# A change to a kernel

A Trainium2 kernel in raw Bass for eight cores. Each change is traced through the code before it is run; then its result is given, and at the end why.

## The inputs

From the reference program:

~~~python
kernel_name = 'mk_recurrent_d1_jaxref_1024_9c03bb'
def setup_inputs(seed: int = 0):
    np.random.seed(seed)
    _w = jnp.asarray
    def _L0_attn_setup():
        import jax, jax.numpy as jnp
        import numpy as np
        EMBED_DIM = 1024
        NUM_HEADS = 16
        HEAD_DIM = EMBED_DIM // NUM_HEADS
        BATCH = 2
        SEQ = 2048
        key = jax.random.key(seed)
        ks = jax.random.split(key, 9)
        f16 = jnp.float16
        def w(k):
            return (jax.random.normal(k, (EMBED_DIM, EMBED_DIM), dtype=jnp.float32) * 0.02).astype(f16)
        def b(k):
            return (jax.random.normal(k, (EMBED_DIM,), dtype=jnp.float32) * 0.02).astype(f16)
        hidden = (jax.random.normal(ks[0], (BATCH, SEQ, EMBED_DIM), dtype=jnp.float32) * 0.5).astype(f16)
        return {'hidden_states': hidden, 'wq': w(ks[1]), 'bq': b(ks[2]), 'wk': w(ks[3]), 'bk': b(ks[4]), 'wv': w(ks[5]), 'bv': b(ks[6]), 'wo': w(ks[7]), 'bo': b(ks[8])}
    _L0_attn_in = _L0_attn_setup()
    def _L0_ffn_setup():
        import jax, jax.numpy as jnp
        import numpy as np
        R = 64
        key = jax.random.key(seed)
        k1, k2, k3 = jax.random.split(key, 3)
        B, S, D_IN, D_OUT = (8, 4096, 1024, 1024)
        x = jax.random.normal(k1, (B, S, D_IN), dtype=jnp.float32)
        weight = jax.random.normal(k2, (D_OUT, D_IN), dtype=jnp.float32) * (1.0 / np.sqrt(D_IN))
        disha = jax.random.normal(k3, (R, D_OUT), dtype=jnp.float32) * 0.01
        return {'x': x, 'weight': weight, 'disha': disha}
    _L0_ffn_in = _L0_ffn_setup()
    _d = {
        "L0_attn_hidden_states": _L0_attn_in["hidden_states"],
        "L0_attn_wq": _L0_attn_in["wq"],
        "L0_attn_bq": _L0_attn_in["bq"],
        "L0_attn_wk": _L0_attn_in["wk"],
        "L0_attn_bk": _L0_attn_in["bk"],
        "L0_attn_wv": _L0_attn_in["wv"],
        "L0_attn_bv": _L0_attn_in["bv"],
        "L0_attn_wo": _L0_attn_in["wo"],
        "L0_attn_bo": _L0_attn_in["bo"],
        "L0_ffn_weight": _L0_ffn_in["weight"],
        "L0_ffn_disha": _L0_ffn_in["disha"],
    }
    _x0 = _d["L0_attn_hidden_states"]
    _d["L0_attn_hidden_states"] = jax.random.normal(jax.random.fold_in(jax.random.key(seed), 1), (8, 2048, 1024), dtype=_x0.dtype)
    del _x0
    return _d
~~~

## The kernel

This version passes the check below.

~~~python
import numpy as np
import concourse.bass as bass
import concourse.mybir as mybir
from concourse.bass_utils import run_bass_kernel_spmd
from contextlib import ExitStack
F32 = mybir.dt.float32
F16 = mybir.dt.float16
AF = mybir.ActivationFunctionType
ALU = mybir.AluOpType
T, E, H, D = 2048, 1024, 16, 64
NP = 128
NTT = T // NP
ECH = E // NP
NTC = 4
NPAIR = H // 2
MM_US = 0.2155
EXP_SET = "natural_log_exp_and_others"
def batches():
    out, u = [], 0
    for tc in range(NTC):
        for p in range(NPAIR):
            for sc in range(0, 4 * tc + 4, 2):
                out.append((tc, p, [(u + i, sc + i, max(0, sc + i - 4 * tc) * NP) for i in range(2)]))
                u += 2
    return out
def fillers(tc):
    n = 4 * tc
    K = [[("K", t, p), ("Q", t, p)] for t in (tc, tc + 1) for p in range(NPAIR)]
    v0, v1 = ([("V", tt, h) for tt in range(n, n + 4)] for h in range(2))
    if tc == 3:
        return (K[2] + K[3] + v1[:2] + K[4] + K[5] + K[6] + K[7] + v1[2:] +
                [("O", tt, h) for tt in range(12) for h in range(2)])
    if tc == 0:
        q = [K[1], K[2], K[3] + v1[:1], K[4] + v1[1:2], K[5] + v1[2:], K[6], K[7], K[8] + K[9]]
    else:
        q = [v0, K[2] + K[3][:1], K[3][1:] + v1[:1], K[4] + v1[1:2], K[5] + v1[2:], K[6], K[7], K[8] + K[9]]
    if tc == 2:
        for i in range(4):
            q[3 + i] = q[3 + i] + [("V", 12 + i, 0)]
    for i in range(4):
        q[i].insert(0, ("LN", n + 4 + i))
        q[i + 1].insert(0, ("T", n + 4 + i))
    for i in range(1, 4):
        q[i][:2] = [q[i][1], q[i][0]]
    for i in range(16):
        if i // 2 == 4 * tc + (i // 2) % 4:
            q[(4 if tc == 0 else 0) + i // 2 % 4].append(("WEFF", i))
    return sum(q, [])
QUOTA = [[23] * NPAIR, [25] * NPAIR, [29] * NPAIR, [56, 56, 26, 37, 37, 37, 36, 35]]
BEHIND = 6
AHEAD = 12
MARGIN = 0.15
GATES = {(1, 5): (0, 1, 2), (1, 7): (3, 4, 5), (2, 2): (6, 7, 8), (2, 7): (9, 10, 11), (3, 1): (12, 13, 14, 15)}
NEVER = float("inf")
def schedule():
    order, tiles = [], []
    bs = batches()
    def whole(kind, *which):
        n = len(tiles)
        tiles.append((kind,) + which)
        order.append(("T", n) + which if kind == "T" else ("MM", n, 0, ECH))
        order.append(("EV", n) + tiles[n])
        if kind == "Q":
            order.append(("WQK", 3))
    order += [("LNS", 0), ("LNR", 0), ("LNA", 0), ("LNS", 1), ("LNR", 1), ("LNS", 2), ("LNR", 2)]
    for tt in range(4):
        whole("T", tt)
        if tt < 3:
            order.append(("LNA", tt + 1))
        if tt == 0:
            order += [("LNS", 3), ("LNR", 3)]
        if tt > 0:
            whole("V", tt - 1, 0)
    whole("V", 3, 0)
    order += [("XL", 4), ("XL", 5), ("WL", 0), ("WL", 1)]
    whole("K", 0, 0)
    whole("Q", 0, 0)
    done = {("tile", len(tiles) - 1): 0.0, ("ev", len(tiles) - 2): 0.5, ("ev", len(tiles) - 1): 1.1,
            ("XL", 4): 4.0, ("XL", 5): 5.0, ("WL", 0): 8.0, ("WL", 1): 9.0, ("WQK", 1): 0.0, ("WQK", 2): 0.0,
            ("WQK", 3): 4.0}
    for n, x in enumerate(tiles):
        done[x] = 0.0 if x[0] != "Q" else 1.1
    for tt in range(4):
        done["LNA", tt] = done["LNS", tt] = done["T-", tt] = 0.0
    free = {"PE": 0.0, "ACT": 0.0, "DVE": 0.0, "POOL": 0.0}
    clock = [0.0]
    def there(what, after=0.0):
        return done.get(what, NEVER) + after <= clock[0]
    def take(engine, us, what, *token):
        free[engine] = clock[0] + us
        done[what] = clock[0] + us
        if token:
            order.append(token)
    unit_batch = {u: b for b, x in enumerate(bs) for u, _, _ in x[2]}
    unit_info = {u: (x[0], x[1], sc, off) for x in bs for u, sc, off in x[2]}
    units = len(unit_info)
    s_next, v_next, e_next, m_next = [0], [0], [0], [0]
    sums, evictions, rests, weff, norms, stores, reloads = [], [], [], [], [], [], []
    loads = []
    queue, cur, given, target = [], [None, 0], [0], [0.0]
    burst, silu = [], [None]
    left = {}
    gates_left = []
    residuals = [(tt, h) for tt in range(12, 16) for h in range(2)]
    last_residual = [0.0]
    masked = [u for u in range(units) if unit_info[u][2] >= 4 * unit_info[u][0]]
    def o_index(tt, h):
        return 2 * tt + h
    def fill_ready():
        n = len(tiles)
        if cur[0] is not None:
            return True
        if not there(("ev", n - 2), 0.3):
            return False
        src = burst if burst and burst[0] == "now" else None
        if src:
            return len(src) > 1 and there(("WEFF", 15), 0.3)
        while queue and queue[0][0] in ("LN", "WEFF"):
            w = queue.pop(0)
            (norms if w[0] == "LN" else weff).append(w[1])
        for j in range(min(3, len(queue))):
            w = queue[j]
            if w[0] in ("LN", "WEFF"):
                break
            ok = (there(("LNA", w[1]), 0.2) if w[0] == "T" else
                  there(("T", w[1]), 0.2) if w[0] == "V" else
                  there(("T", 4 * w[1] + 3), 0.2) and there(("WQK", 8 * w[1] + w[2])) if w[0] in "KQ" else
                  there(("NRM", w[1] // 4 * 8 + 7), 0.3) and there(("WO",)))
            if ok:
                if j and w[0] != "O":
                    queue.insert(0, queue.pop(j))
                    return True
                if not j:
                    return True
        return False
    def fill():
        if cur[0] is None:
            now_burst = burst and burst[0] == "now"
            w = burst.pop(1) if now_burst else queue.pop(0)
            cur[0], cur[1] = len(tiles), 0
            tiles.append(w)
            if w[0] == "T":
                take("PE", 0.62, ("tile", cur[0]), "T", cur[0], w[1])
                done["T-", w[1]] = done["tile", cur[0]]
                evictions.append(cur[0])
                given[0] += 2
                cur[0] = None
                return
        n, a = cur
        take("PE", MM_US, ("mm",), "MM", n, a, a + 1)
        cur[1] = a + 1
        if tiles[n][0] != "G":
            given[0] += 1
        if cur[1] == ECH:
            done["tile", n] = free["PE"]
            evictions.append(n)
            cur[0] = None
            w = tiles[n]
            if w[0] == "Q" and 8 * w[1] + w[2] + 3 < 32:
                order.append(("WQK", 8 * w[1] + w[2] + 3))
                done["WQK", 8 * w[1] + w[2] + 3] = clock[0] + 4.5
            if burst and burst[0] == "now" and len(burst) == 1:
                burst.clear()
            elif burst and burst[0] == "soon" and (w[0] != "G"):
                burst[1] -= 1
    def tensor():
        if burst and burst[0] == "soon" and cur[0] is None and burst[1] <= 0 and not any(
                w == ("V", 14, 1) and burst[2][0] == 12 for w in queue):
            burst[:] = ["now"] + [("G", tt, h) for tt in burst[2] for h in range(2)]
        if burst:
            if fill_ready():
                fill()
            return
        b = s_next[0]
        ready = False
        if b < len(bs):
            tc, p, us = bs[b]
            ready = there(("K", tc, p), 0.3) and there(("Q", tc, p), 0.3) and b - v_next[0] < 3
            if b:
                u = us[0][0]
                ready = ready and there(("E", u - 2), 0.15) and there(("E", u - 1), MARGIN - (512 - us[0][2]) / 2400)
        late = given[0] < target[0] - BEHIND and (queue or cur[0] is not None)
        can = fill_ready()
        if ready and not (late and can):
            tc, p, us = bs[b]
            t = clock[0] + 0.1
            for u, sc, off in us:
                t += (512 - off) / 2400
                done["S", u] = t
            take("PE", t + 0.1 - clock[0], ("S-", b), "S", b)
            s_next[0] += 1
            mine = [x for x in bs if x[:2] == (tc, p)]
            act = [sum(0.22 + 2 * (512 - off) * 0.83e-3 for _, _, off in x[2]) for x in mine]
            target[0] += QUOTA[tc][p] * act[us[0][1] // 2] / sum(act)
            if tc == 3 and p == 0 and us[0][1] == 0:
                order.extend([("XR", 0), ("XR", 1)])
                done["XR", 0] = done["XR", 1] = clock[0] + 4.0
            if us[0][1] == 0:
                queue.extend(left.pop(tc, []))
            return
        b = v_next[0]
        if b < min(s_next[0], len(bs) - 2):
            tc, p, us = bs[b]
            ok = True
            for u, sc, off in us:
                ok = ok and there(("mask", u) if sc >= 4 * tc else ("E", u), 0.2) and there(("V", sc, p // 4), 0.3)
            if us[0][1] == 0 and b:
                ok = ok and there(("NRM", 8 * tc + p - 1), 0.3)
            if ok:
                take("PE", sum(2 * (512 - off) for _, _, off in us) / 2400, ("PV", b), "PV", b)
                v_next[0] += 1
                if us[1][1] == 4 * tc + 3:
                    sums.append(8 * tc + p)
                    done["sums", 8 * tc + p] = free["PE"]
                    if (tc, p) in GATES:
                        burst[:] = ["soon", 1 + (cur[0] is not None), GATES[tc, p]]
                        gates_left[:] = [("G", tt, h) for tt in GATES[tc, p] for h in range(2)]
                return
        if can and given[0] < target[0] + AHEAD:
            fill()
    def scalar():
        if silu[0] == "on":
            if evictions and tiles[evictions[0]][0] == "G" and there(("tile", evictions[0]), 0.2):
                n = evictions.pop(0)
                take("ACT", 0.62, ("ev", n), "EV", n, *tiles[n])
                done[tiles[n]] = free["ACT"]
                gates_left.remove(tiles[n])
                if not gates_left:
                    take("ACT", 0.62 + 1.35, ("exp",), "EXP")
                    silu[0] = None
                    if tiles[n][1] == 15:
                        order.append(("WO",))
                        done["WO",] = clock[0] + 11.0
            return
        for tt in norms[:1]:
            if there(("LNS", tt), 0.1) and ("LNR", tt) not in done:
                take("ACT", 0.6, ("LNR", tt), "LNR", tt)
                return
        u = e_next[0]
        if u < units and there(("S", u), 0.15) and (u < 6 or there(("PV", unit_batch[u - 6]), 0.1)):
            take("ACT", 0.22 + 2 * (512 - unit_info[u][3]) * 0.83e-3, ("E", u), "E", unit_batch[u], u % 2)
            e_next[0] += 1
            return
        if burst and gates_left and e_next[0] == 2 * s_next[0]:
            take("ACT", 1.35, ("silu",), "SILU")
            silu[0] = "on"
    def vector():
        if evictions and tiles[evictions[0]][0] != "G" and there(("tile", evictions[0]), 0.27):
            n = evictions[0]
            w = tiles[n]
            ok = True
            if w[0] == "O":
                m = o_index(w[1], w[2])
                ok = m < 4 or there(("ST", m - 4))
            if w[:2] == ("Q", 2):
                ok = there(("WEFF", 15))
            if ok:
                evictions.pop(0)
                take("DVE", 0.77 if w[0] in "KQ" else 0.71, ("ev", n), "EV", n, *w)
                done[w] = free["DVE"]
                if w == ("Q", 3, 7):
                    order.append(("XF",))
                    done["XF",] = clock[0] + 8.0
                if w == ("V", NTT - 1, 1):
                    order.append(("BO",))
                if w[0] == "O":
                    rests.append((n, w[1], w[2]))
                return
        if sums and there(("sums", sums[0]), 0.27):
            k = sums[0]
            for us, piece in ((1.5, "NRA"), (1.2, "NRB"), (1.45, "NRM")):
                if (piece, k) not in done:
                    take("DVE", us, (piece, k), piece, k)
                    break
            if ("NRM", k) in done:
                sums.pop(0)
            return
        soon = min([done.get(("tile", n), NEVER) + 0.27 for n in evictions[:1]] +
                   [done.get(("sums", k), NEVER) + 0.27 for k in sums[:1]] + [NEVER])
        def room(us):
            return not clock[0] < soon < clock[0] + 0.6 * us
        if norms:
            tt = norms[0]
            if ("LNS", tt) not in done:
                if there(("XL", tt)) and there(("LNA", tt - 2)) and room(1.7):
                    take("DVE", 1.75, ("LNS", tt), "LNS", tt)
                    return
            elif there(("LNR", tt), 0.1) and there(("T-", tt - 1), 0.27) and room(0.65):
                take("DVE", 0.65, ("LNA", tt), "LNA", tt)
                norms.pop(0)
                if tt + 2 < NTT:
                    loads.append(tt + 2)
                return
        if rests:
            n, tt, h = rests[0]
            if there(("XR", tt)) and room(1.55):
                rests.pop(0)
                take("DVE", 1.6, ("OM", n), "OM", n, tt, h)
                stores.append((n, tt, h))
                return
        if weff and there(("WL", weff[0])) and room(0.68):
            i = weff.pop(0)
            take("DVE", 0.7, ("WEFF", i), "WEFF", i)
            if i + 2 < 2 * ECH:
                reloads.append(i + 2)
    def gpsimd():
        if m_next[0] < len(masked):
            u = masked[m_next[0]]
            if there(("E", u), 0.1):
                take("POOL", 0.72, ("mask", u))
                m_next[0] += 1
                return
        open_masks = m_next[0] < len(masked) and masked[m_next[0]] < 2 * s_next[0]
        if residuals and there(("XF",)) and there(("G", 15, 1), 0.1) and not open_masks:
            m = 8 - len(residuals)
            if clock[0] - last_residual[0] > 8.0 and (m < 2 or there(("O", 3, 1))) and (m < 6 or there(("O", 7, 1))):
                take("POOL", 3.0, ("XB", m), "XB", *residuals.pop(0))
                last_residual[0] = clock[0]
    def sync():
        for tt in [tt for tt in loads if there(("LNA", tt - 2), 0.1)]:
            loads.remove(tt)
            order.append(("XL", tt))
            done["XL", tt] = clock[0] + 3.5
        for i in [i for i in reloads if there(("WEFF", i - 2), 0.1)]:
            reloads.remove(i)
            order.append(("WL", i))
            done["WL", i] = clock[0] + 4.0
        for n, tt, h in [x for x in stores if there(("OM", x[0]), 0.1)]:
            stores.remove((n, tt, h))
            order.append(("ST", tt, h))
            done["ST", o_index(tt, h)] = clock[0] + 2.5
            if h == 1 and tt + 2 < 12:
                order.append(("XR", tt + 2))
                done["XR", tt + 2] = clock[0] + 3.5
    for tc in range(NTC):
        left[tc] = fillers(tc)
    while (s_next[0] < len(bs) or v_next[0] < len(bs) - 2 or e_next[0] < units or queue or cur[0] is not None or
           evictions or sums or rests or stores or residuals or m_next[0] < len(masked)):
        for engine, step in (("ACT", scalar), ("DVE", vector), ("POOL", gpsimd), ("PE", tensor)):
            if free[engine] <= clock[0]:
                step()
        sync()
        clock[0] += 0.02
        assert clock[0] < 2000, (s_next, v_next, e_next, queue[:3], cur, evictions, sums, burst, silu)
    last = [len(tiles) + i for i in range(8)]
    tiles += [("O", tt, h) for tt in range(12, 16) for h in range(2)]
    order.append(("PV", len(bs) - 2))
    for n in last[:2]:
        order.append(("MM", n, 0, ECH - 1))
    order += [("PV", len(bs) - 1)]
    for n in last[2:4]:
        order.append(("MM", n, 0, ECH - 1))
    order += [("NRA", 31), ("NRB", 31), ("NRM", 31)]
    for n in last[:4]:
        order.append(("MM", n, ECH - 1, ECH))
    for i, n in enumerate(last):
        if i >= 4:
            order.append(("MM", n, 0, ECH))
        order.append(("EV", n) + tiles[n])
        order.append(("ST",) + tiles[n][1:])
    schedule.us = clock[0]
    return order, tiles
def build_program():
    nc = bass.Bass("TRN2", target_bir_lowering=False)
    x_d = nc.dram_tensor("x", [T, E], F16, kind="ExternalInput").ap()
    wqk_d = nc.dram_tensor("wqk", [NPAIR, NP, 2 * ECH * NP], F16, kind="ExternalInput").ap()
    wv_d = nc.dram_tensor("wv", [2, NP, ECH, 512], F16, kind="ExternalInput").ap()
    wo_d = nc.dram_tensor("wo", [NP, ECH, E], F16, kind="ExternalInput").ap()
    wT_d = nc.dram_tensor("wT", [E, E], F32, kind="ExternalInput").ap()
    disha_d = nc.dram_tensor("disha", [64, E], F32, kind="ExternalInput").ap()
    bqk_d = nc.dram_tensor("bqk", [NP, 2 * ECH], F16, kind="ExternalInput").ap()
    bv_d = nc.dram_tensor("bv", [1, E], F16, kind="ExternalInput").ap()
    bo_d = nc.dram_tensor("bo", [1, E], F16, kind="ExternalInput").ap()
    tri_d = nc.dram_tensor("tri", [NP, NP], F16, kind="ExternalInput").ap()
    eye_d = nc.dram_tensor("eye", [NP, NP], F16, kind="ExternalInput").ap()
    out_d = nc.dram_tensor("out", [T, E], F32, kind="ExternalOutput").ap()
    base = (nc.sbuf_base + 31) // 32 * 32
    top = nc.sbuf_top
    used = 0
    def at(name, shape, dtype, off=None):
        nonlocal used
        per = int(np.prod(shape[1:])) * mybir.dt.size(dtype)
        if off is None:
            off = used
            used += (per + 31) // 32 * 32
        assert base + off + per <= top, (name, off, per, top - base)
        return nc.alloc_sbuf_tensor_at(name, shape, dtype, offset=base + off)
    KT = at("KT", [NP, ECH, T], F16)
    Vp = at("Vp", [NP, NTT, NPAIR, 192], F16)
    XG = at("XG", [NP, NTT + 1, ECH, NP], F16)
    o_QA = used
    QA = [at(f"QA{i}", [NP, ECH, 512], F16) for i in range(NTC - 1)]
    o_weff = used
    Weff = at("Weff", [NP, ECH, E], F16)
    o_wv = used
    wv = at("wv_sb", [NP, 2, ECH, 512], F16)
    wo = at("wo_sb", [NP, ECH, E], F16, o_weff)
    QA.append(at("QA3", [NP, ECH, 512], F16, o_wv))
    esb = [at(f"esb{i}", [NP, 512], F32, o_wv + 8192 + 2048 * i) for i in range(4)]
    o_wqk = used
    wqk = [at(f"wqk{i}", [NP, 2, ECH, NP], F16) for i in range(3)]
    o_PT = used
    PT = [at(f"PT{i}", [NP, 2, 512], F16) for i in range(6)]
    tS = at("tS", [NP, 512], F32)
    rS = at("rS", [NP, 16], F32)
    Rb = at("Rb", [NP, 512], F32)
    xin = [at(f"xin{i}", [NP, E], F16) for i in range(2)]
    xn = at("xn", [NP, E], F16)
    tri = at("tri_sb", [NP, NP], F16)
    eye = at("eye_sb", [NP, NP], F16)
    o_bvo = used
    bvb = at("bvb", [NP, E], F16)
    bob = at("bob", [NP, E], F16, o_bvo)
    st6 = [at(f"st6_{i}", [NP, 12], F32) for i in range(2)]
    mv = [at(f"mv_{i}", [NP, 2], F32) for i in range(2)]
    lnv = [at(f"lnv_{i}", [NP, 1], F32) for i in range(2)]
    rstd = [at(f"rstd_{i}", [NP, 1], F32) for i in range(2)]
    neg2 = at("neg2", [NP, 1], F32)
    epsc = at("epsc", [NP, 1], F32)
    bqk16 = at("bqk16", [NP, 2 * ECH], F16)
    bqk = at("bqk", [NP, 2 * ECH], F32)
    xfirst = [at(f"xfirst{i}", [NP, E], F16, o_PT + 2048 * i) for i in range(4)]
    wbuf = [at(f"wbuf{i}", [NP, 512], F32, o_QA + 2 * 8192 + 2048 * i) for i in range(2)]
    D2 = at("D2", [NP, E], F32, o_QA + 2 * 8192 + 4096)
    xlast = [at(f"xlast{i}", [NP, E], F16, o_wqk + 2048 * i) for i in range(4)]
    elast = [at(f"elast{i}", [NP, 512], F32, o_wqk + 8192 + 2048 * i if i < 2 else o_QA + 2048 * (i - 2))
             for i in range(8)]
    tlast = [at(f"tlast{i}", [NP, 512], F32, o_PT + 2048 * i) for i in range(6)]
    ORDER, TILES = schedule()
    BS = batches()
    UNITS = [(u, tc, p, sc, off) for tc, p, units in BS for u, sc, off in units]
    masks = list(np.cumsum([1 if sc >= 4 * tc else 0 for _, tc, _, sc, _ in UNITS]))
    nth, seen = [], {}
    for t in TILES:
        nth.append(seen.get(t[0], 0))
        seen[t[0]] = nth[-1] + 1
    o_nth = {t[1:]: nth[n] for n, t in enumerate(TILES) if t[0] == "O"}
    BY_DVE = [27, 31]
    BY_POOL = [24, 25, 26, 28, 29, 30]
    tile_no = {t: n for n, t in enumerate(TILES)}
    def bank_of(n):
        k = n - (len(TILES) - 8)
        if k < 0 or k >= 6:
            return n % 2
        return (n % 2) if k < 2 else 2 + (k - 2)
    with ExitStack() as ctx:
        e = ctx.enter_context
        PSS = e(nc.psum_tensor("PSS", [NP, 4, 512], F32))
        PSO = e(nc.psum_tensor("PSO", [NP, 2, 512], F32))
        PSF = e(nc.psum_tensor("PSF", [NP, 2, 512], F32))
        sem = lambda n: e(nc.semaphore(n))
        s_eye, s_tri, s_bqk16, s_bv, s_bo, s_d2 = (sem(n) for n in ("s_eye", "s_tri", "s_bqk16", "s_bv", "s_bo", "s_d2"))
        s_wv = [sem(f"s_wv{i}") for i in range(2)]
        s_wo = sem("s_wo")
        s_wqk = [sem(f"s_wqk{i}") for i in range(3)]
        s_wt = [sem(f"s_wt{i}") for i in range(2)]
        s_xf = [sem(f"s_xf{i}") for i in range(4)]
        s_x = [sem(f"s_x{i}") for i in range(2)]
        s_ones, s_cst, s_cst0, s_weff = sem("s_ones"), sem("s_cst"), sem("s_cst0"), sem("s_weff")
        s_st, s_mv, s_ln, s_rstd, s_xn = (sem(n) for n in ("s_st", "s_mv", "s_ln", "s_rstd", "s_xn"))
        s_xl = sem("s_xl")
        s_tile = sem("s_tile")
        s_ev = {k: sem(f"s_ev{k}") for k in "TVKQGO"}
        s_s, s_exp, s_mask, s_pv = sem("s_s"), sem("s_exp"), sem("s_mask"), sem("s_pv")
        s_turn, s_inv, s_rb, s_nrm = (sem(n) for n in ("s_turn", "s_inv", "s_rb", "s_nrm"))
        s_mul, s_add, s_addp, s_bog, s_xb = (sem(n) for n in ("s_mul", "s_add", "s_addp", "s_bog", "s_xb"))
        s_out = [sem(f"s_out{i}") for i in range(4)]
        s_outlast = sem("s_outlast")
        block = e(nc.Block())
        def ps(n):
            b = bank_of(n)
            return PSF[:, b, :] if b < 2 else PSS[:, b - 2, :]
        psT = [PSF.ap().bitcast(F16)[:, i, :] for i in range(2)]
        tri2 = bass.AP(tri.ap().tensor, tri.ap().offset, [list(tri.ap().ap[0]), [0, 2], [1, NP]])
        spread = bass.AP(rS.ap().tensor, rS.ap().offset, [list(rS.ap().ap[0]), [1, 16], [0, 32]])
        def out_buffer(m):
            return esb[m % 4] if m < 24 else elast[m - 24]
        def keys(tc, ec):
            return XG[:, 4 * tc + 1:4 * tc + 5, ec, :]
        @block.sync
        def sync_program(sp):
            sp.dma_start(out=xfirst[0][:], in_=x_d[0:NP, :]).then_inc(s_xf[0], 16)
            sp.dma_start(out=eye[:], in_=eye_d).then_inc(s_eye, 16)
            for tt in range(1, 3):
                sp.dma_start(out=xfirst[tt][:], in_=x_d[tt * NP:(tt + 1) * NP, :]).then_inc(s_xf[tt], 16)
            sp.dma_start(out=wv[:, 0], in_=wv_d[0]).then_inc(s_wv[0], 16)
            sp.dma_start(out=xfirst[3][:], in_=x_d[3 * NP:4 * NP, :]).then_inc(s_xf[3], 16)
            sp.dma_start(out=bvb[:], in_=bv_d.to_broadcast([NP, E])).then_inc(s_bv, 16)
            sp.dma_start(out=bqk16[:], in_=bqk_d).then_inc(s_bqk16, 16)
            sp.dma_start(out=tri[:], in_=tri_d).then_inc(s_tri, 16)
            for c in range(3):
                sp.dma_start(out=wqk[c][:], in_=wqk_d[c].rearrange(
                    "p (a e o) -> p a e o", a=2, e=ECH)).then_inc(s_wqk[c], 16)
                if c == 1:
                    sp.dma_start(out=wv[:, 1], in_=wv_d[1]).then_inc(s_wv[1], 16)
            for t in ORDER:
                if t[0] == "WQK":
                    c = t[1]
                    sp.wait_ge(s_tile, tile_no["Q", (c - 3) // 8, (c - 3) % 8] + 1)
                    sp.dma_start(out=wqk[c % 3][:], in_=wqk_d[c % 8].rearrange(
                        "p (a e o) -> p a e o", a=2, e=ECH)).then_inc(s_wqk[c % 3], 16)
                elif t[0] == "XL" and t[1] >= 4:
                    tt = t[1]
                    if tt >= 6:
                        sp.wait_ge(s_xn, tt - 1)
                    sp.dma_start(out=xin[tt % 2][:], in_=x_d[tt * NP:(tt + 1) * NP, :]).then_inc(s_x[tt % 2], 16)
                elif t[0] == "WL":
                    i, ec, h = t[1], t[1] // 2, t[1] % 2
                    if i == 0:
                        sp.dma_start(out=D2[0:64, :], in_=disha_d).then_inc(s_d2, 16)
                        sp.dma_start(out=D2[64:128, :], in_=disha_d).then_inc(s_d2, 16)
                    if i >= 2:
                        sp.wait_ge(s_weff, i - 1)
                    sp.dma_start(out=wbuf[h][:], in_=wT_d[ec * NP:(ec + 1) * NP, h * 512:(h + 1) * 512]).then_inc(
                        s_wt[h], 16)
                elif t[0] == "BO":
                    sp.wait_ge(s_ev["V"], 2 * NTT)
                    sp.dma_start(out=bob[:], in_=bo_d.to_broadcast([NP, E])).then_inc(s_bo, 16)
                elif t[0] == "WO":
                    sp.wait_ge(s_tile, tile_no["G", NTT - 1, 1] + 1)
                    sp.dma_start(out=wo[:], in_=wo_d).then_inc(s_wo, 16)
                elif t[0] == "XR":
                    tt = t[1]
                    if tt < 2:
                        sp.wait_ge(s_xn, 15 + tt)
                    else:
                        sp.wait_ge(s_add, 2 * tt - 2)
                    sp.dma_start(out=xin[tt % 2][:], in_=x_d[tt * NP:(tt + 1) * NP, :]).then_inc(s_x[tt % 2], 16)
                elif t[0] == "XF":
                    sp.wait_ge(s_tile, tile_no["Q", 3, 7] + 1)
                    for i in range(4):
                        sp.dma_start(out=xlast[i][:], in_=x_d[(12 + i) * NP:(13 + i) * NP, :]).then_inc(s_xl, 16)
                elif t[0] == "ST":
                    _, tt, h = t
                    m = o_nth[tt, h]
                    if m < 24:
                        sp.wait_ge(s_add, m + 1)
                    elif m in BY_DVE:
                        sp.wait_ge(s_add, 24 + BY_DVE.index(m) + 1)
                    else:
                        sp.wait_ge(s_addp, BY_POOL.index(m) + 1)
                    sp.dma_start(out=out_d[tt * NP:(tt + 1) * NP, h * 512:(h + 1) * 512],
                                 in_=out_buffer(m)[:]).then_inc(s_out[m % 4] if m < 24 else s_outlast, 16)
            for i in range(4):
                sp.wait_ge(s_out[i], 16 * len(range(i, 24, 4)))
            sp.wait_ge(s_outlast, 16 * 8)
        @block.tensor
        def tensor_program(pe):
            pe.wait_ge(s_eye, 16)
            def bank_free(n):
                if n >= 2 and bank_of(n) < 2:
                    before = n - 2 if n < len(TILES) - 2 else n - 6
                    pe.wait_ge(s_ev[TILES[before][0]], nth[before] + 1)
            for t in ORDER:
                if t[0] == "T":
                    _, n, tt = t
                    pe.wait_ge(s_xn, tt + 1)
                    bank_free(n)
                    for j in range(ECH):
                        ins = pe.transpose(psT[n % 2][:, j * NP:(j + 1) * NP], xn[:, j * NP:(j + 1) * NP], eye[:])
                    ins.then_inc(s_tile, 1)
                elif t[0] == "MM":
                    _, n, a, b = t
                    kind, i, j = TILES[n]
                    if a == 0:
                        bank_free(n)
                        if kind == "V":
                            pe.wait_ge(s_ev["T"], i + 1)
                            pe.wait_ge(s_wv[j], 16)
                        elif kind in "KQ":
                            pe.wait_ge(s_ev["T"], 4 * i + 4)
                            pe.wait_ge(s_wqk[(8 * i + j) % 3], 16 * ((8 * i + j) // 3 + 1))
                        elif kind == "G":
                            pe.wait_ge(s_weff, 2 * ECH)
                        else:
                            pe.wait_ge(s_nrm, 2 * (8 * (i // 4) + 8 - (b < ECH)))
                            pe.wait_ge(s_wo, 16)
                            if bank_of(n) >= 2:
                                pe.wait_ge(s_exp, len(UNITS))
                    elif kind == "O" and i >= 12:
                        pe.wait_ge(s_nrm, 64)
                    for ec in range(a, b):
                        if kind == "V":
                            l, r = XG[:, i + 1, ec, :], wv[:, j, ec, :]
                        elif kind == "K":
                            l, r = wqk[(8 * i + j) % 3][:, 0, ec, :], keys(i, ec)
                        elif kind == "Q":
                            l, r = wqk[(8 * i + j) % 3][:, 1, ec, :], keys(i, ec)
                        elif kind == "G":
                            l, r = XG[:, i + 1, ec, :], Weff[:, ec, j * 512:(j + 1) * 512]
                        else:
                            l, r = QA[i // 4][:, ec, i % 4 * NP:(i % 4 + 1) * NP], wo[:, ec, j * 512:(j + 1) * 512]
                        ins = pe.matmul(ps(n), l, r, start=ec == 0, stop=ec == ECH - 1)
                    if b == ECH:
                        ins.then_inc(s_tile, 1)
                elif t[0] == "S":
                    tc, p, units = BS[t[1]]
                    if units[0][1] == 0:
                        pe.wait_ge(s_ev["K"], 8 * tc + p + 1)
                        pe.wait_ge(s_ev["Q"], 8 * tc + p + 1)
                    for i, (u, sc, off) in enumerate(units):
                        if u >= 2:
                            pe.wait_ge(s_exp, u - 1)
                        for h in range(2):
                            ins = pe.matmul(PSS[:, 2 * i + h, off:512],
                                            KT[64 * h:64 * h + 64, p, sc * NP:(sc + 1) * NP],
                                            QA[tc][64 * h:64 * h + 64, p, off:512], start=True, stop=True)
                        ins.then_inc(s_s, 1)
                elif t[0] == "PV":
                    tc, p, units = BS[t[1]]
                    for u, sc, off in units:
                        if sc >= 4 * tc:
                            pe.wait_ge(s_mask, int(masks[u]))
                        else:
                            pe.wait_ge(s_exp, u + 1)
                        pe.wait_ge(s_ev["V"], nth[tile_no["V", sc, p // 4]] + 1)
                        if u == 0:
                            pe.wait_ge(s_ones, 1)
                        first, last = sc == 0, sc == 4 * tc + 3
                        if sc == 0 and u > 0:
                            pe.wait_ge(s_nrm, 2 * (8 * tc + p) - 1)
                        pe.matmul(PSO[:, 0, off:512], Vp[:, sc, p, 0:128], PT[u % 6][:, 0, off:512],
                                  start=first, stop=last)
                        if sc == 0 and u > 0:
                            pe.wait_ge(s_nrm, 2 * (8 * tc + p))
                        pe.matmul(PSO[:, 1, off:512], Vp[:, sc, p, 64:192], PT[u % 6][:, 1, off:512],
                                  start=first, stop=last).then_inc(s_pv, 1)
        @block.vector
        def vector_program(dve):
            for t in ORDER:
                if t[0] == "LNS":
                    tt = t[1]
                    if tt < 4:
                        x = xfirst[tt]
                        dve.wait_ge(s_xf[tt], 16)
                    else:
                        x = xin[tt % 2]
                        dve.wait_ge(s_x[tt % 2], 16 * (tt // 2 - 1))
                    if tt >= 2:
                        dve.wait_ge(s_mv, tt - 1)
                    dve.bn_stats(st6[tt % 2][:, 0:6], x[:, 0:512]).then_inc(s_st, 1)
                    dve.bn_stats(st6[tt % 2][:, 6:12], x[:, 512:1024]).then_inc(s_st, 1)
                    dve.wait_ge(s_st, 2 * tt + 2)
                    if tt >= 2:
                        dve.wait_ge(s_xn, tt - 1)
                    dve.bn_aggr(mv[tt % 2][:], st6[tt % 2][:]).then_inc(s_mv, 1)
                elif t[0] == "LNA":
                    tt = t[1]
                    dve.wait_ge(s_rstd, tt + 1)
                    if tt >= 1:
                        dve.wait_ge(s_tile, tile_no["T", tt - 1] + 1)
                    x = xfirst[tt] if tt < 4 else xin[tt % 2]
                    dve.tensor_scalar(xn[:], x[:], mv[tt % 2][:, 0:1], rstd[tt % 2][:],
                                      ALU.subtract, ALU.mult).then_inc(s_xn, 1)
                elif t[0] == "WEFF":
                    ec, h = t[1] // 2, t[1] % 2
                    c = slice(h * 512, (h + 1) * 512)
                    if t[1] == 0:
                        dve.wait_ge(s_d2, 32)
                    dve.wait_ge(s_wt[h], 16 * (ec + 1))
                    dve.tensor_add(Weff[:, ec, c], wbuf[h][:], D2[:, c]).then_inc(s_weff, 1)
                elif t[0] == "EV" and t[2] == "T" and t[3] >= 4:
                    _, n, _, tt = t
                    dve.wait_ge(s_tile, n + 1)
                    dve.tensor_copy(XG[:, tt + 1, :, :].rearrange("p a b -> p (a b)"), psT[n % 2]).then_inc(s_ev["T"], 1)
                elif t[0] == "EV" and t[2] == "V":
                    _, n, _, tt, h = t
                    if tt + h == 0:
                        dve.wait_ge(s_bv, 16)
                    dve.wait_ge(s_tile, n + 1)
                    v = Vp[:, tt, 4 * h:4 * h + 4, :]
                    v = bass.AP(v.tensor, v.offset, [list(v.ap[0]), [192, 4], [128, 2], [1, 64]])
                    dve.tensor_tensor(v, ps(n).rearrange("p (a b c) -> p a b c", a=4, b=2),
                                      bvb[:, h * 512:(h + 1) * 512].rearrange("p (a b c) -> p a b c", a=4, b=2),
                                      ALU.add).then_inc(s_ev["V"], 1)
                elif t[0] == "EV" and t[2] in "KQ":
                    _, n, kind, tc, p = t
                    if kind == "K" and tc + p == 0:
                        dve.wait_ge(s_bqk16, 16)
                        dve.tensor_copy(bqk[:], bqk16[:]).then_inc(s_cst, 1)
                        dve.wait_ge(s_cst, 1)
                    dve.wait_ge(s_tile, n + 1)
                    if kind == "K":
                        dve.tensor_scalar(KT[:, p, tc * 512:(tc + 1) * 512], ps(n), bqk[:, p:p + 1], None,
                                          ALU.add).then_inc(s_ev["K"], 1)
                    else:
                        if tc == 2 and p == 0:
                            dve.wait_ge(s_weff, 2 * ECH)
                        dve.tensor_scalar(QA[tc][:, p, :], ps(n), bqk[:, 8 + p:9 + p], None,
                                          ALU.add).then_inc(s_ev["Q"], 1)
                elif t[0] == "EV" and t[2] == "O":
                    _, n, _, tt, h = t
                    m = nth[n]
                    c = slice(h * 512, (h + 1) * 512)
                    g = XG[:, tt, 4 * h:4 * h + 4, :].rearrange("p a b -> p (a b)")
                    dve.wait_ge(s_tile, n + 1)
                    dve.wait_ge(s_ev["G"], 2 * tt + h + 1)
                    if m < 24:
                        if m == 0:
                            dve.wait_ge(s_bo, 16)
                        if m >= 4:
                            dve.wait_ge(s_out[m % 4], 16 * (m // 4))
                        dve.tensor_tensor(esb[m % 4][:], ps(n), bob[:, c], ALU.add).then_inc(s_ev["O"], 1)
                    else:
                        if m == 30:
                            dve.wait_ge(s_addp, 2)
                        t_m = tlast[(m - 24) % 6]
                        dve.tensor_tensor(t_m[:], ps(n), g, ALU.mult).then_inc(s_ev["O"], 1)
                        if m in BY_DVE:
                            dve.wait_ge(s_ev["O"], m + 1)
                            dve.wait_ge(s_xb, m - 23)
                            dve.tensor_tensor(out_buffer(m)[:], out_buffer(m)[:], t_m[:], ALU.add).then_inc(s_add, 1)
                elif t[0] == "OM":
                    _, n, tt, h = t
                    m = nth[n]
                    c = slice(h * 512, (h + 1) * 512)
                    g = XG[:, tt, 4 * h:4 * h + 4, :].rearrange("p a b -> p (a b)")
                    dve.wait_ge(s_ev["O"], m + 1)
                    dve.tensor_tensor(esb[m % 4][:], esb[m % 4][:], g, ALU.mult).then_inc(s_mul, 1)
                    dve.wait_ge(s_mul, m + 1)
                    dve.wait_ge(s_x[tt % 2], 16 * (6 + tt // 2 + 1))
                    dve.tensor_tensor(esb[m % 4][:], esb[m % 4][:], xin[tt % 2][:, c], ALU.add).then_inc(s_add, 1)
                elif t[0] == "NRA":
                    k = t[1]
                    tc, p = k // 8, k % 8
                    dve.wait_ge(s_pv, sum(8 * (4 * c + 4) for c in range(tc)) + (p + 1) * (4 * tc + 4))
                    dve.transpose(tS[0:64, :], PSO[64:128, 0, :])
                    dve.transpose(tS[64:128, :], PSO[0:64, 1, :]).then_inc(s_turn, 1)
                elif t[0] == "NRB":
                    k = t[1]
                    dve.wait_ge(s_turn, k + 1)
                    dve.reciprocal(rS[:], tS[:].rearrange("p (a b) -> p a b", b=32)[:, :, 0]).then_inc(s_inv, 1)
                    dve.wait_ge(s_inv, k + 1)
                    dve.transpose(Rb[:], spread).then_inc(s_rb, 1)
                elif t[0] == "NRM":
                    k = t[1]
                    tc, p = k // 8, k % 8
                    dve.wait_ge(s_rb, k + 1)
                    dve.tensor_tensor(QA[tc][0:64, p, :], PSO[0:64, 0, :], Rb[0:64, :],
                                      ALU.mult).then_inc(s_nrm, 1)
                    dve.tensor_tensor(QA[tc][64:128, p, :], PSO[64:128, 1, :], Rb[64:128, :],
                                      ALU.mult).then_inc(s_nrm, 1)
        @block.scalar
        def scalar_program(act):
            act.preload_act_table_set(EXP_SET)
            act.wait_ge(s_cst0, 1)
            for t in ORDER:
                if t[0] == "LNR":
                    tt = t[1]
                    act.wait_ge(s_mv, tt + 1)
                    if tt >= 2:
                        act.wait_ge(s_xn, tt - 1)
                    act.activation(lnv[tt % 2][:], mv[tt % 2][:, 1:2], AF.Ln, bias=epsc[:]).then_inc(s_ln, 1)
                    act.wait_ge(s_ln, tt + 1)
                    act.activation(rstd[tt % 2][:], lnv[tt % 2][:], AF.Exp, scale=-0.5).then_inc(s_rstd, 1)
                elif t[0] == "SILU":
                    act.preload_act_table(AF.Silu)
                elif t[0] == "EXP":
                    act.preload_act_table_set(EXP_SET)
                elif t[0] == "EV" and t[2] == "G":
                    _, n, _, tt, h = t
                    act.wait_ge(s_tile, n + 1)
                    g = XG[:, tt, 4 * h:4 * h + 4, :].rearrange("p a b -> p (a b)")
                    act.activation(g, ps(n), AF.Silu).then_inc(s_ev["G"], 1)
                elif t[0] == "EV" and t[2] == "T" and t[3] < 4:
                    _, n, _, tt = t
                    act.wait_ge(s_tile, n + 1)
                    act.activation(XG[:, tt + 1, :, :].rearrange("p a b -> p (a b)"), psT[n % 2],
                                   AF.Copy).then_inc(s_ev["T"], 1)
                elif t[0] == "E":
                    tc, p, units = BS[t[1]]
                    u, sc, off = units[t[2]]
                    act.wait_ge(s_s, u + 1)
                    if u >= 6:
                        act.wait_ge(s_pv, u - 5)
                    act.activation(PT[u % 6][:, :, off:512], PSS[:, 2 * t[2]:2 * t[2] + 2, off:512],
                                   AF.Exp, bias=neg2[:], scale=0.125).then_inc(s_exp, 1)
        @block.gpsimd
        def gpsimd_program(pool):
            pool.memset(neg2[:], -2.0)
            pool.memset(epsc[:], 1e-5).then_inc(s_cst0, 1)
            pool.wait_ge(s_xn, 4)
            pool.memset(Vp[:, :, :, 64:128].rearrange("p t q c -> p (t q) c"), 1.0).then_inc(s_ones, 1)
            pool.wait_ge(s_tri, 16)
            for t in ORDER:
                if t[0] == "S":
                    tc, p, units = BS[t[1]]
                    for u, sc, off in units:
                        if sc >= 4 * tc:
                            pool.wait_ge(s_exp, u + 1)
                            a = PT[u % 6][:, :, off:off + NP]
                            pool.tensor_tensor(a, a, tri2, ALU.mult).then_inc(s_mask, 1)
                elif t[0] == "XB":
                    _, tt, h = t
                    m = o_nth[tt, h]
                    c = slice(h * 512, (h + 1) * 512)
                    if m == 24:
                        pool.wait_ge(s_bo, 16)
                        pool.wait_ge(s_xl, 64)
                    if m == 26 or m == 30:
                        pool.wait_ge(s_tile, tile_no["O", 3 if m == 26 else 7, 1] + 1)
                    pool.wait_ge(s_ev["G"], 2 * tt + h + 1)
                    g = XG[:, tt, 4 * h:4 * h + 4, :].rearrange("p a b -> p (a b)")
                    pool.tensor_tensor(out_buffer(m)[:], bob[:, c], g, ALU.mult).then_inc(s_bog, 1)
                    pool.wait_ge(s_bog, m - 23)
                    pool.tensor_tensor(out_buffer(m)[:], out_buffer(m)[:], xlast[tt - 12][:, c],
                                       ALU.add).then_inc(s_xb, 1)
                elif t[0] == "EV" and t[2] == "O":
                    _, n, _, tt, h = t
                    m = nth[n]
                    if m in BY_POOL:
                        pool.wait_ge(s_ev["O"], m + 1)
                        pool.tensor_tensor(out_buffer(m)[:], out_buffer(m)[:], tlast[(m - 24) % 6][:],
                                           ALU.add).then_inc(s_addp, 1)
    return nc
def make_inputs(inputs):
    f16 = np.float16
    x = np.asarray(inputs["L0_attn_hidden_states"])
    wq = np.asarray(inputs["L0_attn_wq"])
    wk = np.asarray(inputs["L0_attn_wk"])
    wv = np.asarray(inputs["L0_attn_wv"])
    wo = np.asarray(inputs["L0_attn_wo"])
    bq = np.asarray(inputs["L0_attn_bq"])
    bk = np.asarray(inputs["L0_attn_bk"])
    bv = np.asarray(inputs["L0_attn_bv"])
    bo = np.asarray(inputs["L0_attn_bo"])
    w = np.asarray(inputs["L0_ffn_weight"])
    disha = np.asarray(inputs["L0_ffn_disha"])
    def by_pair(a):
        return a.reshape(NPAIR, NP, ECH, NP).transpose(0, 3, 2, 1)
    def by_row(a):
        return np.ascontiguousarray(a.reshape(E, ECH, NP).transpose(2, 1, 0))
    common = dict(
        wqk=np.ascontiguousarray(np.stack([by_pair(wk), by_pair(wq)], axis=2)).reshape(NPAIR, NP, 2 * ECH * NP),
        wv=np.ascontiguousarray(by_row(wv).reshape(NP, ECH, 2, 512).transpose(2, 0, 1, 3)), wo=by_row(wo),
        wT=np.ascontiguousarray(w.T.astype(np.float32)),
        disha=np.ascontiguousarray(disha.astype(np.float32)),
        bqk=np.ascontiguousarray(np.concatenate([bk.reshape(ECH, NP).T, bq.reshape(ECH, NP).T], axis=1)),
        bv=np.ascontiguousarray(bv.reshape(1, E)),
        bo=np.ascontiguousarray(bo.reshape(1, E)),
        tri=np.triu(np.ones((NP, NP), dtype=f16)),
        eye=np.eye(NP, dtype=f16),
    )
    return [dict(x=np.ascontiguousarray(x[b]), **common) for b in range(8)]
def kernel(**inputs):
    in_maps = make_inputs(inputs)
    nc = build_program()
    res = run_bass_kernel_spmd(nc, in_maps, core_ids=list(range(8)))
    return np.stack([res.results[b]["out"] for b in range(8)], axis=0)
~~~

## The check

Each version is built for the chip and then run in the instruction-level simulator with its race detector on. The run must end, and the outputs must be finite and agree with the reference within bounds. A version can fail by a data race, a semaphore race, a deadlock, NaN or inf, wrong values, a read of memory that it has not written, or a refusal by the build. The simulator fills memory that was never written with NaN and refuses most reads of bytes that still belong to an earlier tile. The race detector takes semaphore waits and drains, with what follows from them, as order. Queue order serves between TensorE's matmuls and transposes, except in the row-tile case below; on another engine it does not order a compute instruction's write after an earlier compute instruction's read, whatever the distance. It also counts as data races, when nothing orders them, two engines on one PSUM bank and 32-partition quadrant, reads included; two matmuls from different row tiles of one tiling mode into one bank and quadrant; and two Pool instructions in which different Q7 cores both read or both write the same 16 partitions, the cores being counted from each operand's start partition. A wait on an engine's compute instruction covers its earlier compute instructions. Most reads of SBUF or PSUM bytes last written under another tensor's name are refused, padding included.

## Change 1, to the kernel above

~~~diff
--- before.py
+++ after.py
@@ -46,10 +46,11 @@
         if i // 2 == 4 * tc + (i // 2) % 4:
             q[(4 if tc == 0 else 0) + i // 2 % 4].append(("WEFF", i))
     return sum(q, [])
+TURNED = (1, 2, 3)
 QUOTA = [[23] * NPAIR, [25] * NPAIR, [29] * NPAIR, [56, 56, 26, 37, 37, 37, 36, 35]]
 BEHIND = 6
 AHEAD = 12
-MARGIN = 0.15
+MARGIN = -0.2
 GATES = {(1, 5): (0, 1, 2), (1, 7): (3, 4, 5), (2, 2): (6, 7, 8), (2, 7): (9, 10, 11), (3, 1): (12, 13, 14, 15)}
 NEVER = float("inf")
 def schedule():
@@ -178,14 +179,14 @@
             ready = there(("K", tc, p), 0.3) and there(("Q", tc, p), 0.3) and b - v_next[0] < 3
             if b:
                 u = us[0][0]
-                ready = ready and there(("E", u - 2), 0.15) and there(("E", u - 1), MARGIN - (512 - us[0][2]) / 2400)
+                ready = ready and there(("E", u - 2), 0.15) and there(("E", u - 1), 0.05 + MARGIN - (512 - us[0][2]) / 2400)
         late = given[0] < target[0] - BEHIND and (queue or cur[0] is not None)
         can = fill_ready()
         if ready and not (late and can):
             tc, p, us = bs[b]
             t = clock[0] + 0.1
             for u, sc, off in us:
-                t += (512 - off) / 2400
+                t = max(t, done.get(("E", u - 2), 0.0) + 0.15) + (512 - off) / 2400
                 done["S", u] = t
             take("PE", t + 0.1 - clock[0], ("S-", b), "S", b)
             s_next[0] += 1
@@ -232,6 +233,10 @@
                         order.append(("WO",))
                         done["WO",] = clock[0] + 11.0
             return
+        for k in sums[:1]:
+            if k // 8 not in TURNED and ("LNK", k) not in done and there(("sums", k), 0.15):
+                take("ACT", 1.9, ("LNK", k), "LNK", k)
+                return
         for tt in norms[:1]:
             if there(("LNS", tt), 0.1) and ("LNR", tt) not in done:
                 take("ACT", 0.6, ("LNR", tt), "LNR", tt)
@@ -241,7 +246,7 @@
             take("ACT", 0.22 + 2 * (512 - unit_info[u][3]) * 0.83e-3, ("E", u), "E", unit_batch[u], u % 2)
             e_next[0] += 1
             return
-        if burst and gates_left and e_next[0] == 2 * s_next[0]:
+        if burst and gates_left and all(("LNK", k) in done or k // 8 in TURNED for k in sums) and e_next[0] == 2 * s_next[0]:
             take("ACT", 1.35, ("silu",), "SILU")
             silu[0] = "on"
     def vector():
@@ -268,15 +273,17 @@
                 return
         if sums and there(("sums", sums[0]), 0.27):
             k = sums[0]
-            for us, piece in ((1.5, "NRA"), (1.2, "NRB"), (1.45, "NRM")):
+            for us, piece in ((1.5, "NRA"), (1.2, "NRB")) * (k // 8 in TURNED) + ((1.45, "NRM"),):
                 if (piece, k) not in done:
-                    take("DVE", us, (piece, k), piece, k)
+                    if piece != "NRM" or k // 8 in TURNED or there(("LNK", k), 0.1):
+                        take("DVE", us, (piece, k), piece, k)
                     break
             if ("NRM", k) in done:
                 sums.pop(0)
-            return
+            if free["DVE"] > clock[0]:
+                return
         soon = min([done.get(("tile", n), NEVER) + 0.27 for n in evictions[:1]] +
-                   [done.get(("sums", k), NEVER) + 0.27 for k in sums[:1]] + [NEVER])
+                   [done.get(("sums" if k // 8 in TURNED else "LNK", k), NEVER) + 0.27 for k in sums[:1]] + [NEVER])
         def room(us):
             return not clock[0] < soon < clock[0] + 0.6 * us
         if norms:
@@ -358,7 +365,6 @@
             order.append(("MM", n, 0, ECH))
         order.append(("EV", n) + tiles[n])
         order.append(("ST",) + tiles[n][1:])
-    schedule.us = clock[0]
     return order, tiles
 def build_program():
     nc = bass.Bass("TRN2", target_bir_lowering=False)
~~~

### Trace

1. The hunks, in order.
 - `TURNED = (1, 2, 3)` is new, and `MARGIN` goes from 0.15 to -0.2. Both are read only inside `schedule()`.
 - In `tensor()`, the readiness test of a score batch uses `0.05 + MARGIN - ...`, and `done["S", u]` is modelled as `max(t, done.get(("E", u - 2), 0.0) + 0.15) + ...`. This alters the places of S tokens in `order`.
 - In `scalar()`, a new token `("LNK", k)` costs 1.9 on ACT when `k // 8 not in TURNED`, that is for k = 0..7.
 - The SILU condition gains a test on LNK.
 - In `vector()`, the pieces NRA and NRB are emitted only when `k // 8 in TURNED`. NRM for other k is gated on `there(("LNK", k), 0.1)`. The unconditional `return` becomes conditional on `free["DVE"] > clock[0]`, and `soon` uses the LNK time for those k.
 - `schedule.us = clock[0]` is removed.
 - No hunk touches anything in `build_program()`: its buffers, semaphores and handlers stay as printed.

2. `MARGIN` and the score test. For a full unit (off = 0) the test on E(u-1) was 0.15 - 0.213 = -0.063 and becomes 0.05 - 0.2 - 0.213 = -0.363. A score batch can be placed earlier in `order`. Is the PSS bank still protected? The emitted code keeps `if u >= 2: pe.wait_ge(s_exp, u - 1)`, which for unit u requires exps 0..u-2. Unit u writes banks `2*i` and `2*i+1` with i = u % 2, last read by the exp of unit u-2. For u = 2 the wait is `s_exp >= 1`, so exp 0 is done. That wait is independent of MARGIN, so this place holds.

3. `done.get(("E", u - 2), 0.0)`. For u = 0 the keys are E(-2) and E(-1), which default to 0.0. For u >= 2, `ready` already demands E(u-2), and for the second unit of the batch E(u-1) of the batch before, to be in `done`. No exception and no wrong key results; only modelled times shift.

4. Does `schedule()` itself still terminate? For k = 0 the batch at which `us[1][1] == 4 * tc + 3` appends 0 to `sums` and sets `done["sums", 0]`. At the next free ACT slot `scalar()` sees 0 not in (1, 2, 3), LNK absent and sums there after 0.15, and takes `("LNK", 0)`. `silu[0]` cannot be "on" here, because GATES begins at (1, 5). In `vector()` the tuple expression `(...) * False + ((1.45, "NRM"),)` gives only NRM; after LNK 0 plus 0.1, NRM 0 is taken, `("NRM", 0) in done` holds and `sums` pops. The same goes for k = 7. For k = 8, `8 // 8 = 1` is in TURNED, and NRA, NRB and NRM follow as before. The loop makes progress, so the assertion on 2000 gives no reason to expect a refusal. `schedule.us` has no other printed reader.

5. Where does `("LNK", k)` go in the programs? The scalar program tests `LNR`, `SILU`, `EXP`, `EV` with "G", `EV` with "T", and `E`. None matches LNK. The sync, tensor, vector and gpsimd programs have no such branch either. The two-element token raises no index error, because each `t[2]` test stands behind `t[0] == "EV"`. The token is silently ignored: no instruction and no increment come from it.

6. What do the skipped tokens for k = 0..7 take away? NRA 0..7 held the wait on `s_pv`, the two transposes that write `tS`, and the `s_turn` increment. NRB 0..7 held the wait on `s_turn`, the reciprocal into `rS` with `s_inv`, and the transpose into `Rb` with `.then_inc(s_rb, 1)`. All are gone for the eight pairs of tc = 0.

7. What does NRM 0 still ask for? The vector program's branch is unchanged: `dve.wait_ge(s_rb, k + 1)`, then the two multiplies that read `Rb` and increment `s_nrm`. For k = 0 the wait is `s_rb >= 1`. The only printed increment of `s_rb` is in the NRB branch, on the DVE. The first NRB token in `order` is now `("NRB", 8)`, since k = 0..7 emit none.

8. Can NRB 8 come ahead of NRM 0 on the DVE? `sums` is FIFO and `vector()` looks only at `sums[0]`; k = 8 is appended after k = 7, and PV of pair p is scheduled only once `NRM` of the preceding pair is there (`ok and there(("NRM", 8 * tc + p - 1), 0.3)`). So the DVE's program has NRM 0, then NRM 1, up to NRM 7, and only then NRA 8 and NRB 8. The DVE stands at NRM 0 with `s_rb = 0`, and every instruction that could raise `s_rb` stands behind it in the same queue. The Trainium skill describes the VectorE queue as strict FIFO, so nothing behind can pass. The wait is never met.

9. Do the others stop as well? The tensor program at PV of (tc 0, p 1), unit sc = 0, waits `s_nrm >= 2*1 - 1 = 1`; `s_nrm` stays 0. Scores run ahead until K or Q of a later pair needs a DVE eviction, or until exps stall on `s_pv` for PT slots. The sync program's final `wait_ge(s_out[0], 96)` and `wait_ge(s_outlast, 128)` are never reached with stores done. Every schedule ends here.

10. Even past that point, NRB 8 would wait `s_turn >= 9` while NRA 8 would have made it 1. A second unmeetable wait of the same kind lies there.

11. Could another failure come earlier? `Rb` unwritten would be a read of NaN or unwritten bytes, but the multiply lies behind the blocked wait, so it is never issued. Before NRM 0 the added DVE freedom only interleaves LNS, LNA, OM and WEFF pieces, whose waits count by tt, m or i. An LNS in the freed slot, say tt = 4, still waits `s_x[0] >= 16` and `s_mv >= 3`; bn_aggr waits `s_st >= 10` and `s_xn >= 3`. LNA 4 waits `s_rstd >= 5` and the tile of T 3. Those tokens keep their order per kind. No race shows there, and no new operand or allocation exists for the build to refuse.

12. Weighing: the certain fault is the DVE waiting on `s_rb >= 1` with all of its increments behind it in its own queue. It is met on every schedule, at the first normalisation, ahead of the `s_turn` count. A NaN or unwritten read of `Rb` is shielded by that same wait. The forecast is a deadlock.

Verdict before the run: it deadlocks (chance of passing: 2 in 100).

### Result

The version deadlocked.

~~~text
DeadlockException: Deadlock detected!
simulate(): machine quiescent with 5 timeline(s) still parked — deadlock:
  Core 0: DVE waits for an instruction of its own.
  Core 0: DVE is stuck at I-4668 (EventSemaphore, just before kernel.py:745): s_rb (Sem143) is 0 and must be >= 1. DVE I-4813 (StreamTranspose, kernel.py:740) would add 1, but comes 145 instructions after this wait, on the same engine; 23 more instructions would add to it.
  Core 0: PL is stuck at I-6661 (EventSemaphore, just before kernel.py:798): s_exp (Sem138) is 8 and must be >= 9. ACT I-5580 (Activation, kernel.py:782) would add 1, but comes 7 instructions after I-5573, where ACT is stuck; 311 more instructions would add to it.
  Core 0: ACT is stuck at I-5573 (EventSemaphore, just before kernel.py:759): s_mv (Sem125) is 5 and must be >= 6. DVE I-4681 (BNStatsAggregate, kernel.py:652) would add 1, but comes 13 instructions after I-4668, where DVE is stuck; 10 more instructions would add to it.
  Core 0: SP is stuck at I-141 (EventSemaphore, just before kernel.py:506): s_tile (Sem130) is 14 and must be >= 15. PE I-564 (Matmult, kernel.py:599) would add 1, but comes 28 instructions after I-536, where PE is stuck; 161 more instructions would add to it.
  Core 0: PE is stuck at I-536 (EventSemaphore, just before kernel.py:599): s_evT (Sem131) is 4 and must be >= 5. DVE I-4672 (TensorCopy, kernel.py:671) would add 1, but comes 4 instructions after I-4668, where DVE is stuck; 11 more instructions would add to it.
~~~

## Trying a fix

Steps 5 and 8 found it: DVE sits at `s_rb` 0, `>= 1`, before its own incrementing transpose. A repair must give LNK its reciprocals on ACT, raising `s_turn` and `s_rb` eight times, and lower the NRB wait on `s_inv` by eight.

~~~diff
--- before.py
+++ after.py
@@ -737,5 +737,5 @@
                     dve.wait_ge(s_turn, k + 1)
                     dve.reciprocal(rS[:], tS[:].rearrange("p (a b) -> p a b", b=32)[:, :, 0]).then_inc(s_inv, 1)
-                    dve.wait_ge(s_inv, k + 1)
+                    dve.wait_ge(s_inv, k - 7)
                     dve.transpose(Rb[:], spread).then_inc(s_rb, 1)
                 elif t[0] == "NRM":
@@ -760,4 +760,12 @@
                     act.wait_ge(s_ln, tt + 1)
                     act.activation(rstd[tt % 2][:], lnv[tt % 2][:], AF.Exp, scale=-0.5).then_inc(s_rstd, 1)
+                elif t[0] == "LNK":
+                    k = t[1]
+                    tc, p = k // 8, k % 8
+                    act.wait_ge(s_pv, sum(8 * (4 * c + 4) for c in range(tc)) + (p + 1) * (4 * tc + 4))
+                    act.activation(tS[0:64, :], PSO[64:128, 0, :], AF.Ln)
+                    act.activation(tS[64:128, :], PSO[0:64, 1, :], AF.Ln).then_inc(s_turn, 1)
+                    act.wait_ge(s_turn, k + 1)
+                    act.activation(Rb[:], tS[:], AF.Exp, scale=-1.0).then_inc(s_rb, 1)
                 elif t[0] == "SILU":
                     act.preload_act_table(AF.Silu)
~~~

Two Ln activations and one Exp give 1/sum in `Rb`; `s_rb` and `s_turn` reach 8 before NRB 8, and `s_inv` then needs 1. Reuse of `tS`, `Rb` and PSO is ordered through `s_rb`, `s_nrm`, PV and `s_pv`. The risks are an activation that moves partitions by 64, rounding of Ln and Exp, and a second fault in the new token order; all seem small. Chance of passing: 85 in 100.

The patched version passed the check.

The run confirms that the LNK branch and the lowered `s_inv` wait together end the deadlock; neither hunk was run alone, nor the patched version on a chip. It cures the fault and keeps the change's LNK place on ACT; the Ln and Exp are the patch's own, for the change prints only the token. "A repair must" is too strong: rebasing NRB's wait on `s_turn` would serve as well as raising it, LNK could raise `s_inv` in place of the lowered wait, and 0 in `TURNED` would bring back NRA and NRB for those pairs, at the price of the change's aim. In exchange, `k - 7` holds only while `TURNED` leaves out exactly the first eight pairs.

## Why change 1 failed

The deciding rule comes from the code and the message, with the Trainium skill's strict FIFO for VectorE: a wait cannot be met by an instruction behind it in the same queue. Before the change, each NRM had its own pair's NRA and NRB ahead of it in `order`, so every count matched `k + 1`. A chip would hang as well (not run).

The trace in hindsight. Steps 5 to 8 decided it, and they hold. The message confirms the wait and the later increment on the same engine; that LNK is ignored rests on the printed code.

Step 9 names PE's `s_nrm` wait at PV of (tc 0, p 1) first and otherwise leaves open where the engines park. PE did not reach that wait, which it could not have passed with `s_nrm` at 0: the message has PE at `s_evT`, needing 5. By recount this is the bank wait of Q(0, 2), tile 14, on the eviction of T 4, tile 12, which suits "K or Q of a later pair needs a DVE eviction". ACT parks on `s_mv`, so the alternative of exps stalled on `s_pv` was not met first.

Step 10's second fault is real in the code but was not reached in the failing run. The patched version removes it by letting ACT raise `s_turn` for the first eight pairs. `s_inv` had the same slip, which step 10 does not name; there the wait itself is lowered, so NRB 8 asks for 1.

To carry over. When a schedule generator gains a new token or drops old ones, check that every engine program that should act on the new token has a branch for it, and recount each semaphore whose increments went with the dropped tokens against the waits that remain.
